# A change to a kernel

A Trainium2 kernel in raw Bass. Each change is traced through the code before it is run; then its result is given, and at the end why.

## The inputs

From the reference program:

~~~python
kernel_name = 'mk_gnn_ffn_d1_gnn_r32_29fac0'
~~~

The reference program's inputs, by name, type and shape:

~~~text
x: float32 [3125, 256]
src: int32 [50000]
dst: int32 [50000]
edge_weight: float32 [50000]
L0_gnn_W: float32 [256, 256]
L0_gnn_b: float32 [256]
L0_ffn_sW1: float32 [256, 256]
L0_ffn_sb1: float32 [256]
L0_ffn_sW2: float32 [256, 128]
L0_ffn_sb2: float32 [128]
L0_ffn_sW3: float32 [128, 256]
L0_ffn_sb3: float32 [256]
L0_ffn_eW1: float32 [4, 256, 128]
L0_ffn_eb1: float32 [4, 128]
L0_ffn_eW2: float32 [4, 128, 64]
L0_ffn_eb2: float32 [4, 64]
L0_ffn_eW3: float32 [4, 64, 256]
L0_ffn_eb3: float32 [4, 256]
L0_ffn_gW: float32 [256, 4]
L0_ffn_gb: float32 [4]
~~~

## The kernel

This version passes the check below. Parts that the changes do not touch are left out, as marked.

~~~python
from collections import namedtuple
from contextlib import ExitStack
import concourse.bass as bass
from concourse import mybir
P = 128
F32 = mybir.dt.float32
I32 = mybir.dt.int32
ALU = mybir.AluOpType
ACT = mybir.ActivationFunctionType
AX_X = mybir.AxisListType.X
LN_EPS = 1e-5
N_NODES, N_EDGES, D = 3125, 50000, 256
KD = D // P
N_TILES = -(-N_NODES // P)
TAIL = N_NODES - (N_TILES - 1) * P
PAIR = 2 * P
N_CHUNKS = -(-N_EDGES // P)
TAIL_EDGES = N_EDGES - (N_CHUNKS - 1) * P
STEP = 8
COLS = 392
# ... lines 21 to 23 left out
MARGIN = 28
G_TILES = 18
G_NODES = G_TILES * P
G_CHUNKS = -(-(G_NODES + MARGIN) // STEP)
SLOT = 32
TRIPLE = 3
BATCH = 12
QUADS = 3
N_BATCHES = -(-G_CHUNKS // BATCH)
# ... lines 33 to 39 stand in the diff
WIN = 5
HI = N_TILES
GROUP = 4
BLOCK = 16
STEPS_A, STEPS_B, LOOK = 7, 8, 12
THRESH = STEPS_A * STEPS_B
PADDED = 408
# ... lines 47 to 50 left out
DENSE = [Unit("D", 0, 18, 2, PAIR), Unit("D", 1, 20, 2, PAIR), Unit("D", 2, 22, 1, P),
         Unit("D", 3, 23, 2, P + TAIL)]
WINDOWS = [-(-u.tok // WIN) for u in DENSE]
LOADED = [-(-n // GROUP) * GROUP for n in WINDOWS]
REC0 = [sum(LOADED[:v]) for v in range(len(DENSE))]
N_WINDOWS = sum(LOADED)
assert N_EDGES == N_NODES * P // STEP and max(WINDOWS) < THRESH
def chunk_at(b, pos):
    order = [TRIPLE * g + i for i in range(TRIPLE) for g in range(4)]
    order = [j for j in order if b * BATCH + j < G_CHUNKS]
    return order[pos]
def batch_size(b):
    return min(BATCH, G_CHUNKS - b * BATCH)
def quad(b, i):
    return [(pos, chunk_at(b, pos)) for pos in range(batch_size(b)) if chunk_at(b, pos) % TRIPLE == i]
def batches_of(u):
    lo, hi = u.tile * P, u.tile * P + u.tok
    step = STEP * BATCH
    return [b for b in range(N_BATCHES) if step * b - BELOW < hi and step * b - BELOW + REACH > lo]
def users_of(b):
    return [u for u in GATHERED if b in batches_of(u)]
GROUPS = [(v, g) for v in range(len(DENSE)) for g in range(-(-WINDOWS[v] // GROUP))]
BLOCKS = [(v, t0, min(BLOCK, LOADED[v] - t0)) for v in range(len(DENSE))
          for t0 in range(0, LOADED[v], BLOCK)]
def block_of(v, g):
    return [(w, t0 // BLOCK) for w, t0, _ in BLOCKS].index((v, g * GROUP // BLOCK))
# ... lines 77 to 89 stand in the diff
        pieces += [("mult", v, h) for h in range(HI)]
    names = ("lin", "turn", "l1a", "l1b", "l1c", "l2", "tgt", "spr", "l3")
    waiting = {"G": list(GATHERED), "D": list(DENSE)}
# ... lines 93 to 95 left out
    def after(item, plus=0.0):
        return done[item] + plus if item in done else 1e9
    def quad_ready(b, i):
        t = gather[b, i]
        if i == 0 and b > 0:
            t = max(t, after(("quad", b - 1, QUADS - 1), 0.9))
        if i == 0 and b >= KEEP:
            t = max([t] + [after(("merge", u)) for u in users_of(b - KEEP)])
# ... lines 104 to 108 left out
    def start_ready(u):
        t = data_ready(u)
        return max(t, after(("lin", units[-1]), 0.8)) if units else t
    def step_ready(name, u):
        q = units.index(u)
        before = units[q - 1] if q else None
        def free(step, plus):
            return after((step, before), plus) if before else 0.0
        return {"lin": lambda: max(after(("merge", u), 0.9) if u.kind == "G" else 0.0, free("lin", 0.8)),
                "turn": lambda: max(after(("lin", u), 3.6), free("tgt", 0.6)),
                "l1a": lambda: max(after(("turn", u), 0.8), free("l2", 1.3)),
                "l1b": lambda: 0.0,
                "l1c": lambda: after(("l1a", u), 1.0),
                "l2": lambda: after(("l1c", u), 1.0),
                "tgt": lambda: after(("l1a", u), 5.0),
                "spr": lambda: max(after(("tgt", u), 0.6), free("l3", 0.8)),
                "l3": lambda: max(after(("spr", u), 1.0), after(("l2", u), 1.9))}[name]()
    def piece_ready(item):
# ... lines 127 to 133 stand in the diff
        if h:
            return 0.0
        t = after(("build", max(k for k, (w, g) in enumerate(GROUPS) if w == v)), 1.0)
        return max(t, after(("lin", DENSE[v - 1]))) if v else t
    def cost(item):
        name = item[0]
        if name in ("quad", "build"):
            return 0.5 if name == "quad" else 0.95
        u = DENSE[item[1]] if name == "mult" else item[1]
        half = u.tok / PAIR
        return {"mult": 0.86 * half, "merge": 0.5 * len(batches_of(u)), "lin": 1.72 * half,
                "turn": 0.44 * half, "l1a": 2.2 * half, "l1b": 1.75 * half, "l1c": 1.75 * half,
                "l2": 1.9 * half, "tgt": 0.25, "spr": 0.86 * half, "l3": 3.2 * half}[name]
    while quads or pieces or open_units or waiting["G"] or waiting["D"]:
        ready = []
        if quads:
            ready.append((quad_ready(*quads[0]), 0, ("quad",) + quads[0]))
        for rank, (u, left) in enumerate(open_units):
            ready.append((step_ready(left[0], u), 2 + rank, (left[0], u)))
        if len(open_units) < 2:
            for u in [waiting[kind][0] for kind in "DG" if waiting[kind]]:
                ready.append((start_ready(u), 1, ("merge" if u.kind == "G" else "lin", u)))
        if pieces:
            ready.append((piece_ready(pieces[0]), 9, pieces[0]))
        now = max(now, min(r[0] for r in ready))
        _, _, item = min((r for r in ready if r[0] <= now), key=lambda r: (r[1], r[0]))
        name, of = item[0], item[1]
        if name == "quad":
            quads.pop(0)
        elif name in ("build", "mult"):
            pieces.pop(0)
        elif of not in units:
# ... lines 166 to 172 left out
        begin, now = now, now + cost(item)
# ... lines 174 to 226 left out
def build(nc, x, src, src_tail, dst, dst_tail, nxt, nxt_tail, wgt, wgt_tail, rec, gnn_wt, gnn_b, sw1,
          ew1, b1, sw2, ew2, b2, sw3, ew3, b3, gate_w, gate_b, out, force_general=False):
    table = nc.dram_tensor("normalised_rows", [N_NODES, D], F32)
    assert UNITS[0].tok == PAIR and len(UNITS) == len(GATHERED) + len(DENSE)
    with ExitStack() as ctx:
        def sb(name, shape, dt=F32):
            return ctx.enter_context(nc.sbuf_tensor(name, shape, dt))
        def bank(name):
            return ctx.enter_context(nc.psum_tensor(name, [P, 512], F32))
        def sem(name):
            return ctx.enter_context(nc.semaphore(name))
        x_sb = sb("x_sb", [P, N_TILES, D])
        xn_all = sb("xn_all", [P, N_TILES, D])
        stats0 = sb("stats0", [P, N_TILES, 6])
        mv0 = sb("mv0", [P, N_TILES, 2])
# ... lines 242 to 254 stand in the diff
        dst_f = sb("dst_f", [P, PADDED])
        w_all = sb("w_all", [P, COLS])
        starts = sb("starts", [P, COLS])
        rel = sb("rel", [P, BASES, TRIPLE])
        posn = sb("posn", [P, N_BATCHES])
        faults = sb("faults", [P, 8])
        fault = sb("fault", [P, 1])
        worst = sb("worst", [1, 1])
        flag = sb("flag", [1, 1], I32)
        steps5 = sb("steps5", [P, THRESH])
        thresholds = sb("thresholds", [P, THRESH])
        smaller_n = sb("smaller_n", [P, len(DENSE), THRESH])
        begin_f = sb("begin_f", [P, len(DENSE), THRESH])
        begin_d = sb("begin_d", [P, THRESH])
        begin_i = sb("begin_i", [P, len(DENSE), THRESH], I32)
        rows = sb("rows", [P, ROW_SLOTS, D])
        select = sb("select", [P, RING, BATCH, SLOT])
        windows = sb("windows", [P, KEEP, D])
        place = sb("place", [P, KEEP, REACH])
        records = sb("records", [P, N_WINDOWS + GROUP, 3], I32)
        hi_i = sb("hi_i", [P, N_WINDOWS], I32)
        lo_i = sb("lo_i", [P, N_WINDOWS], I32)
# ... lines 277 to 279 left out
        low_1h = sb("low_1h", [P, RING, GROUP, P])
        high_1h = sb("high_1h", [P, RING, GROUP, HI])
        node_1h = sb("node_1h", [P, RING, GROUP, WIN])
        high_node = sb("high_node", [P, RING, GROUP, HI, WIN])
        dense = sb("dense", [P, HI, max(WINDOWS) * WIN])
# ... lines 285 to 290 stand in the diff
        top_row = sb("top_row", [P, P])
        ones = sb("ones", [P, P])
        before = sb("before", [P, E, E])
# ... lines 294 to 340 left out
        src_now = sb("src_now", [P, GEN], I32)
# ... lines 342 to 351 left out
            return t[:, :].rearrange("p (k n) -> p k n", k=2)
        LG = 0
# ... lines 354 to 362 stand in the diff
        s_filled = sem("s_filled")
        s_const = sem("s_const")
        s_stats0 = sem("s_stats0")
        s_var0 = sem("s_var0")
        s_std0 = sem("s_std0")
# ... lines 368 to 381 stand in the diff
        s_rel = sem("s_rel")
        s_posn = sem("s_posn")
        s_smaller = sem("s_smaller")
        s_smaller_n = sem("s_smaller_n")
        s_counted = sem("s_counted")
# ... lines 387 to 392 stand in the diff
        s_flag = sem("s_flag")
        s_table = sem("s_table")
        s_rows = [sem(f"s_rows{j}") for j in range(RING * QUADS)]
        s_used = [sem(f"s_used{j}") for j in range(RING * QUADS)]
# ... lines 397 to 401 left out
        s_records = [sem(f"s_records{i}") for i in range(len(BLOCKS))]
# ... lines 403 to 414 left out
        steps_of_unit = (
            "lin x1 stats var std rstd xn turned xt logits logit top low ex total inv gate gtop "
            "ahead tied tied_before glow gex order rank kept ktotal kinv mix mix_turned mixt "
            "h1a h1b h1 l2 h2 spread mixed end y").split()
# ... lines 419 to 422 left out
        s_gen_idx = sem("s_gen_idx")
        s_gen_rel = sem("s_gen_rel")
# ... lines 425 to 432 stand in the diff
            return [min(unit.tok - t * P, P) for t in range(unit.T)]
        def stores_of(unit):
# ... lines 435 to 438 left out
            return sum(unit.kind == "G" for unit in UNITS[:n])
        def rows_wait(b, i):
# ... lines 441 to 447 stand in the diff
                                 x[t0 * P:(t0 + n) * P, :].rearrange("(t p) d -> p t d", p=P)
                                 ).then_inc(s_x[g], 16)
# ... lines 450 to 461 stand in the diff
                v, t0, n = BLOCKS[i]
                if t0 == 0:
                    sp.wait_ge(s_begin_i, v + 1)
                with sp.Fori(0, n, GROUP) as t:
                    _, begins = nc.values_load_multi_w_load_instructions(
                        begin_i[0:1, v, bass.ds(t + t0, GROUP)], engines=[sp.engine], min_val=0,
                        max_val=N_EDGES - P)
                    for k, at in enumerate(begins):
                        sp.dma_start(records[:, bass.ds(t + (REC0[v] + t0 + k), 1), :].rearrange(
                            "p t c -> p (t c)"), rec[bass.ds(at, P), :]).then_inc(s_records[i], 16)
# ... lines 472 to 485 left out
            def store(n):
                unit = UNITS[n]
                sp.wait_ge(s["y"], n + 1)
                whole, at = unit.tok // P, unit.tile * P
                sp.dma_start(out[at:at + whole * P, :].rearrange("(t p) d -> p t d", p=P),
                             u.y[:, 0:whole, :]).then_inc(s_out, 16)
# ... lines 492 to 503 stand in the diff
                store(n)
            sp.wait_ge(s_out, 16 * stores_before(len(UNITS)))
            for i in range(len(BLOCKS)):
                sp.wait_ge(s_records[i], 16 * BLOCKS[i][2])
        @block.gpsimd
        def _(pool):
            pool.iota(starts[:, :], pattern=[[STEP, COLS]], base=-MARGIN, channel_multiplier=0,
# ... lines 511 to 523 left out
                               channel_multiplier=-64).then_inc(s_const, 1)
            pool.wait_ge(s_const, 6)
# ... lines 526 to 546 stand in the diff
                    for j in range(GEN):
                        pool.indirect_dma_start(
                            rows[:, j, :], None, table[:, :],
# ... lines 550 to 559 stand in the diff
                                rows[:, b % RING * BATCH + pos, :], None, table[:, :],
                                bass.IndirectOffsetOnAxis(ap=src_all[:, c:c + 1], axis=0)
                            ).then_inc(s_rows[slot], 16)
        @block.scalar
        def _(act):
# ... lines 565 to 592 stand in the diff
                act.activation(std0[0:r, t0:t0 + n], mv0[0:r, t0:t0 + n, 1], ACT.Sqrt,
                               bias=eps[0:r, :]).then_inc(s_std0, 1)
# ... lines 595 to 607 stand in the diff
                if b >= KEEP:
                    act.wait_ge(s_merged, 1 + max(unit.i for unit in users_of(b - KEEP)))
# ... lines 610 to 622 left out
            def copy_sums(n):
# ... lines 624 to 630 left out
                if n >= 2:
                    act.wait_ge(s["lin"], n - 1)
                act.activation(sums[n % 2][:, :, 0:unit.tok], by_half(from_ps)[:, :, 0:unit.tok],
                               ACT.Copy).then_inc(s_copied[unit.kind], 1)
            def deviation(q):
                T, n = UNITS[q].T, q + 1
                act.wait_ge(s["var"], n)
                act.activation(u.std[q % 2][:, 0:T], u.mv[q % 2][:, 0:T, 1], ACT.Sqrt,
                               bias=eps[:, :]).then_inc(s["std"], 1)
# ... lines 640 to 654 left out
            def relu1(q, k):
                tok, n = UNITS[q].tok, q + 1
                if k == 0 and q:
                    act.wait_ge(s["l2"], q)
# ... lines 659 to 664 left out
            def relu2(q):
                tok, n = UNITS[q].tok, q + 1
                act.wait_ge(s["l2"], n)
                if q:
                    act.wait_ge(s["end"], q)
                act.activation(u.h2[:, 0, 0:tok], u.hid_ps[1][:, 0:tok], ACT.Relu,
                               bias=b2_sb[:, 0:1])
# ... lines 672 to 676 left out
            act.wait_ge(s_flag, 1)
# ... lines 678 to 709 left out
        def _(pe):
            pe.wait_ge(s_pad, 2)
            pe.wait_ge(s_edge, 1)
            pe.matmul(u.tok_ps[:, 0:BASES], top_row[:, :],
                      dst_f[:, 0:BASES * TRIPLE:TRIPLE], start=True, stop=True).then_inc(s_base, 1)
            for v in range(len(DENSE)):
# ... lines 716 to 721 left out
            pe.wait_ge(s_flag, 1)
            def select_quad(b, i):
                if i == 0:
# ... lines 725 to 733 stand in the diff
                    g = j // TRIPLE
                    final = b * BATCH + j + 1 == G_CHUNKS or i == TRIPLE - 1
                    last = pe.matmul(window_ps[SLOT * g:SLOT * (g + 1), 0:D],
                                     select[:, b % RING, j, :],
                                     rows[:, b % RING * BATCH + pos, :], start=(i == 0), stop=final)
                last.then_inc(s_used[slot], 1)
            def merge(n):
                unit = UNITS[n]
                mine = batches_of(unit)
# ... lines 743 to 770 left out
            def multiply(v, h):
                if h == 0:
                    pe.wait_ge(s_build_copied, sum(w <= v for w, _ in GROUPS))
# ... lines 774 to 783 left out
            def linear(q, ready, count):
# ... lines 785 to 795 left out
                last.then_inc(s["lin"], 1)
            def turn(q):
# ... lines 798 to 826 left out
            def layer2(q):
# ... lines 828 to 836 left out
                last.then_inc(s["l2"], 1)
# ... lines 838 to 888 left out
            with pe.Else():
                for name, what, *more in ORDER["pe"]:
# ... lines 891 to 914 left out
                    elif name == "spr":
# ... lines 916 to 919 left out
        def _(dve):
# ... lines 921 to 923 left out
            dve.memset(dst_i[:, N_CHUNKS - 1:COLS], N_NODES - 1)
            dve.memset(nxt_i[:, N_CHUNKS - 1:COLS], N_NODES - 1)
            dve.memset(src_all[:, N_CHUNKS - 1:COLS], N_NODES - 1)
            dve.memset(w_all[:, N_CHUNKS - 1:COLS], 0.0)
            dve.memset(eps[:, :], LN_EPS)
# ... lines 929 to 939 stand in the diff
                r = P if n == 4 else TAIL
                dve.wait_ge(s_x[g], 16)
                for t in range(t0, t0 + n):
                    last = dve.bn_stats(stats0[0:r, t, :], x_sb[0:r, t, :])
                last.then_inc(s_stats0, 1)
                dve.wait_ge(s_stats0, g + 1)
                for t in range(t0, t0 + n):
                    last = dve.bn_aggr(mv0[0:r, t, :], stats0[0:r, t, :])
                last.then_inc(s_var0, 1)
            def reciprocals(g):
                t0, n = groups[g]
                r = P if n == 4 else TAIL
                dve.wait_ge(s_std0, g + 1)
                dve.reciprocal(rstd0[0:r, t0:t0 + n], std0[0:r, t0:t0 + n]).then_inc(s_rstd0, 1)
                dve.wait_ge(s_rstd0, g + 1)
# ... lines 955 to 967 stand in the diff
                                  ALU.mult).then_inc(s_steps5, 1)
            def count_smaller(v):
                first = DENSE[v].tile * P
                if v:
                    dve.wait_ge(s_smaller_n, v)
                else:
                    dve.wait_ge(s_edge, 1)
                    dve.wait_ge(s_steps5, 1)
                dve.tensor_scalar(thresholds[:, :], steps5[:, :], float(first), None,
                                  ALU.add).then_inc(s_smaller, 1)
                dve.wait_ge(s_smaller, 2 * v + 1)
                cols = dst_f[:, first // STEP - 4:PADDED]
                banded = bass.AP(cols.tensor, cols.offset,
                                 [list(cols.ap[0]), [STEPS_A * 0 + 5, STEPS_A], [0, STEPS_B], [1, LOOK]])
                limits = thresholds[:, :].rearrange("p (a b) -> p a b", a=STEPS_A).unsqueeze(3)
                dve.tensor_tensor(smaller[:, :, :].rearrange("p (a b) i -> p a b i", a=STEPS_A), banded,
                                  limits.to_broadcast([P, STEPS_A, STEPS_B, LOOK]),
                                  ALU.is_lt).then_inc(s_smaller, 1)
                dve.wait_ge(s_smaller, 2 * v + 2)
                dve.tensor_reduce(smaller_n[:, v, :], smaller[:, :, :], AX_X,
                                  ALU.add).then_inc(s_smaller_n, 1)
            def begin_windows(v):
                first = DENSE[v].tile * P
                skipped = float(P * (first // STEP - 4))
                dve.wait_ge(s_counted, v + 1)
                if v:
                    dve.wait_ge(s_begin, 3 * v)
                dve.scalar_tensor_tensor(
                    out=begin_f[:, v, :].rearrange("p (a b) -> p a b", a=STEPS_A),
                    in0=iota[:, 0:STEPS_A].unsqueeze(2).to_broadcast([P, STEPS_A, STEPS_B]),
                    scalar=float(P * 5),
                    in1=u.hid_ps[v % 2][:, v * THRESH:(v + 1) * THRESH].rearrange(
                        "p (a b) -> p a b", a=STEPS_A),
                    op0=ALU.mult, op1=ALU.add).then_inc(s_begin, 1)
                dve.wait_ge(s_begin, 3 * v + 1)
                dve.tensor_scalar(begin_i[:, v, :], begin_f[:, v, :], skipped, float(N_EDGES - P),
                                  ALU.add, ALU.min).then_inc(s_begin_i, 1)
                n = WINDOWS[v]
                dve.tensor_tensor(begin_d[:, 0:n], begin_f[:, v, 1:n + 1], begin_f[:, v, 0:n],
                                  ALU.subtract).then_inc(s_begin, 1)
                dve.wait_ge(s_begin, 3 * v + 2)
                dve.tensor_scalar(begin_d[:, 0:n], begin_d[:, 0:n], float(P), None,
                                  ALU.subtract).then_inc(s_begin, 1)
                dve.wait_ge(s_begin, 3 * v + 3)
                dve.tensor_reduce(faults[:, 3 + v:4 + v], begin_d[:, 0:n], AX_X, ALU.max)
            def edge_places():
                dve.wait_ge(s_base, 1)
                dve.tensor_tensor(rel[:, :, :], dst_f[:, 0:BASES * TRIPLE].rearrange(
                    "p (w t) -> p w t", t=TRIPLE),
                    u.tok_ps[:, 0:BASES].unsqueeze(2).to_broadcast([P, BASES, TRIPLE]),
                    ALU.subtract).then_inc(s_rel, 1)
                for g in range(4):
                    quarter = slice(SLOT * g, SLOT * (g + 1))
                    last = dve.tensor_scalar(
# ... lines 1022 to 1112 stand in the diff
                shape = [P, n, SLOT]
                dve.tensor_tensor(chosen, iota[:, 0:SLOT].unsqueeze(1).to_broadcast(shape),
                                  rel[:, :, :].rearrange("p w t -> p (w t)")[:, c].unsqueeze(
                                      2).to_broadcast(shape), ALU.is_equal).then_inc(s_match, 1)
                dve.wait_ge(s_match, b + 1)
                dve.tensor_tensor(chosen, chosen, w_all[:, c].unsqueeze(2).to_broadcast(shape),
                                  ALU.mult).then_inc(s_select, 1)
# ... lines 1120 to 1126 left out
            def split_records(i):
                v, t0, n = BLOCKS[i]
# ... lines 1129 to 1140 left out
                dve.scalar_tensor_tensor(out=wn_f[:, c], in0=wn_f[:, c], scalar=float(DENSE[v].tile * P),
                                         in1=steps5[:, t0:t0 + n], op0=ALU.subtract,
                                         op1=ALU.subtract).then_inc(s_parts, 1)
            def onehots(k):
# ... lines 1145 to 1148 left out
                if k >= RING:
                    dve.wait_ge(s_built, k - RING + 1)
# ... lines 1151 to 1159 left out
                dve.tensor_tensor(node, node, records[:, c, 2].bitcast(F32).unsqueeze(2).to_broadcast(
                    [P, n, WIN]), ALU.mult).then_inc(s_node_1h, 1)
# ... lines 1162 to 1165 left out
                dve.tensor_tensor(high_node[:, r, 0:n, :, :], high.unsqueeze(3).to_broadcast(both),
                                  node.unsqueeze(2).to_broadcast(both), ALU.mult).then_inc(s_onehot, 1)
            def add_bias(q):
                unit = UNITS[q]
                if q == 0:
                    dve.wait_ge(s_w, 16 * N_LOADS)
                    dve.wait_ge(s_normed, len(groups))
# ... lines 1173 to 1175 left out
            def residual(q):
                unit, T, n = UNITS[q], UNITS[q].T, q + 1
                dve.wait_ge(s_resid, n)
                dve.wait_ge(s["lin"], n)
# ... lines 1180 to 1183 left out
                dve.tensor_tensor(x1[:, 0:T, :], by_half(gathered_ps)[:, 0:T, :],
                                  x_sb[:, unit.tile:unit.tile + T, :], ALU.add).then_inc(s["x1"], 1)
# ... lines 1186 to 1193 left out
            def normalise(q):
                T, n, x1 = UNITS[q].T, q + 1, u.x1[q % 2]
                dve.wait_ge(s["std"], n)
                dve.reciprocal(u.rstd[q % 2][:, 0:T], u.std[q % 2][:, 0:T]).then_inc(s["rstd"], 1)
# ... lines 1198 to 1206 left out
            def route(q):
# ... lines 1208 to 1215 left out
                dve.tensor_reduce(u.top[R], u.logit[R], AX_X, ALU.max).then_inc(s["top"], 1)
                dve.wait_ge(s["top"], n)
                dve.tensor_tensor(u.low[R], u.logit[R], wide(u.top, T),
                                  ALU.subtract).then_inc(s["low"], 1)
            def rank(q):
# ... lines 1221 to 1224 left out
                dve.tensor_reduce(u.total[R], u.ex[R], AX_X, ALU.add).then_inc(s["total"], 1)
                dve.wait_ge(s["total"], n)
                dve.reciprocal(u.inv[R], u.total[R]).then_inc(s["inv"], 1)
                dve.wait_ge(s["inv"], n)
                dve.tensor_tensor(u.gate[R], u.ex[R], wide(u.inv, T), ALU.mult).then_inc(s["gate"], 1)
                dve.wait_ge(s["gate"], n)
                dve.tensor_reduce(u.gtop[R], u.gate[R], AX_X, ALU.max).then_inc(s["gtop"], 1)
# ... lines 1232 to 1235 left out
                dve.tensor_tensor(u.glow[R], u.gate[R], wide(u.gtop, T),
                                  ALU.subtract).then_inc(s["glow"], 1)
                dve.tensor_tensor(u.tied[R], b, a, ALU.is_equal).then_inc(s["tied"], 1)
                dve.wait_ge(s["tied"], n)
                dve.tensor_tensor(u.tied[R], u.tied[R],
                                  before[:, :, :].unsqueeze(1).to_broadcast(two),
                                  ALU.mult).then_inc(s["tied_before"], 1)
# ... lines 1243 to 1246 left out
                dve.tensor_reduce(u.rank[R], u.ahead[R], AX_X, ALU.add).then_inc(s["rank"], 1)
            def mix(q):
# ... lines 1249 to 1252 left out
                dve.scalar_tensor_tensor(out=u.kept[R], in0=u.rank[R], scalar=1.5, in1=u.gex[R],
                                         op0=ALU.is_lt, op1=ALU.mult).then_inc(s["kept"], 1)
                dve.wait_ge(s["kept"], n)
                dve.tensor_reduce(u.ktotal[R], u.kept[R], AX_X, ALU.add).then_inc(s["ktotal"], 1)
                dve.wait_ge(s["ktotal"], n)
                dve.reciprocal(u.kinv[R], u.ktotal[R]).then_inc(s["kinv"], 1)
# ... lines 1259 to 1261 left out
                dve.tensor_tensor(u.mix[:, 0:T, 0:E], u.kept[R], wide(u.kinv, T),
                                  ALU.mult).then_inc(s["mix"], 1)
# ... lines 1264 to 1270 left out
            def weigh(q):
# ... lines 1272 to 1274 left out
                dve.tensor_tensor(u.h2[:, 1:3, 0:tok], u.h2[:, 1:3, 0:tok],
                                  by_half(u.tok_ps)[:, :, 0:tok], ALU.mult).then_inc(s["mixed"], 1)
# ... lines 1277 to 1283 left out
            def fetch_sums(q):
                unit = UNITS[q]
                if q >= 2:
                    dve.wait_ge(s["lin"], q - 1)
                at = unit.tile * P
                dve.tensor_copy(sums[q % 2][:, :, 0:unit.tok],
                                agg_all[:, :, at:at + unit.tok]).then_inc(s_combined, 1)
            with dve.If(dve.value_load(flag[0:1, 0:1], min_val=0, max_val=1)):
                dve.wait_ge(s_src, 16 * 2)
                dve.wait_ge(s_table, 16 * len(groups))
                dve.memset(agg_all[:, :, :], 0.0).then_inc(s_gen_add, 1)
                with dve.Fori(0, COLS // GEN) as g:
                    dve.wait_ge(s_gen_add, g * N_TILES + 1)
                    c = bass.ds(g * GEN, GEN)
                    dve.tensor_copy(w_now[:, :], w_all[:, c])
                    dve.tensor_copy(rel_now[:, :], dst_f[:, c]).then_inc(s_gen_rel, 1)
                    dve.tensor_copy(src_now[:, :], src_all[:, c]).then_inc(s_gen_idx, 1)
                    with dve.Fori(0, N_TILES) as t:
# ... lines 1302 to 1304 left out
                        for j in range(GEN):
                            last = dve.tensor_scalar(gen_select[:, j, :], iota[:, 0:P],
                                                     rel_now[:, j:j + 1], w_now[:, j:j + 1],
                                                     ALU.is_equal, ALU.mult)
                        last.then_inc(s_gen_sel, 1)
                        dve.wait_ge(s_gen_sel, step)
                        dve.tensor_scalar(rel_now[:, :], rel_now[:, :], float(P), None,
                                          ALU.subtract).then_inc(s_gen_rel, 1)
# ... lines 1313 to 1316 left out
                dve.wait_ge(s_gen_add, (COLS // GEN) * N_TILES + 1)
# ... lines 1318 to 1357 left out
def kernel(x, src, dst, edge_weight, L0_gnn_W, L0_gnn_b, L0_ffn_sW1, L0_ffn_sb1, L0_ffn_sW2,
# ... lines 1359 to 1369 left out
    src, dst, edge_weight = np.asarray(src), np.asarray(dst), np.asarray(edge_weight)
# ... lines 1371 to 1395 left out
~~~

## The check

Each version is built for the chip and then run in the instruction-level simulator with its race detector on. The run must end, and the outputs must be finite and agree with the reference within bounds. A version can fail by a data race, a semaphore race, a deadlock, NaN or inf, wrong values, a read of memory that it has not written, or a refusal by the build. The simulator fills memory that was never written with NaN and refuses most reads of bytes that still belong to an earlier tile.

## Change 1, to the kernel above

~~~diff
--- before.py
+++ after.py
@@ -33,7 +33,6 @@
 BASES = 4 * N_BATCHES
 BELOW = MARGIN
 REACH = STEP * (BATCH - 1) + 2 * MARGIN + STEP
-RAW_BATCHES = 3
 RING = 3
 KEEP = 6
 ROW_SLOTS = RING * BATCH
@@ -77,13 +76,11 @@
 def schedule():
     orders = {n: [] for n in ("pe", "act", "dve")}
     done, units = {}, []
-    now, clock, gather = 42.0, 2.0, {}
+    now, clock, gather = 33.0, 36.0, {}
     quads = [(b, i) for b in range(N_BATCHES) for i in range(QUADS)]
     for b, i in quads:
-        if (b, i) == (RAW_BATCHES, 0):
-            clock = 48.0
         clock += 1.25 * len(quad(b, i))
-        gather[b, i] = clock + 3.0 if b >= RAW_BATCHES else 40.0
+        gather[b, i] = clock + 3.0
     pieces = []
     for v in range(len(DENSE)):
         pieces += [("build", k) for k, (w, g) in enumerate(GROUPS) if w == v]
@@ -127,7 +124,7 @@
         if item[0] == "build":
             k = item[1]
             v, g = GROUPS[k]
-            t = 24.0 + 0.65 * (REC0[v] + g // 4 * BLOCK + BLOCK)
+            t = 16.0 + 0.65 * (REC0[v] + g // 4 * BLOCK + BLOCK)
             t = max(t, after(("build", k - 1), 1.6)) if k else t
             return max(t, after(("mult", v - 1, HI - 1))) if v and g == 0 else t
         _, v, h = item
@@ -242,13 +239,7 @@
         std0 = sb("std0", [P, N_TILES])
         rstd0 = sb("rstd0", [P, N_TILES])
         shift0 = sb("shift0", [P, N_TILES])
-        row_stats = sb("row_stats", [P, ROW_SLOTS, 6])
-        row_mv = sb("row_mv", [P, ROW_SLOTS, 2])
-        row_std = sb("row_std", [P, ROW_SLOTS])
-        row_rstd = sb("row_rstd", [P, ROW_SLOTS])
-        row_shift = sb("row_shift", [P, ROW_SLOTS])
         eps = sb("eps", [P, 1])
-        src_first = sb("src_first", [P, RAW_BATCHES * BATCH], I32)
         src_all = sb("src_all", [P, COLS], I32)
         dst_i = sb("dst_i", [P, COLS], I32)
         nxt_i = sb("nxt_i", [P, COLS], I32)
@@ -285,6 +276,7 @@
         dense_flat = dense[:, :, :].rearrange("p h n -> p (h n)")
         away, wrong = dense_flat[:, 0:COLS], dense_flat[:, COLS:2 * COLS]
         smaller = dense_flat[:, 2 * COLS:2 * COLS + THRESH * LOOK].rearrange("p (n i) -> p n i", i=LOOK)
+        shifted = dense_flat[:, 4 * COLS:4 * COLS + G_CHUNKS]
         ident = sb("ident", [P, P])
         iota = sb("iota", [P, REACH])
         part = sb("part", [P, 1])
@@ -354,9 +346,9 @@
         MT = P
         groups = [(4 * g, 4) for g in range(6)] + [(N_TILES - 1, 1)]
         s_x = [sem(f"s_x{g}") for g in range(len(groups))]
-        s_first_src = sem("s_first_src")
         s_edges = sem("s_edges")
         s_nxt = sem("s_nxt")
+        s_wgt = sem("s_wgt")
         s_src = sem("s_src")
         s_w = sem("s_w")
         s_pad = sem("s_pad")
@@ -368,14 +360,6 @@
         s_rstd0 = sem("s_rstd0")
         s_shift0 = sem("s_shift0")
         s_normed = sem("s_normed")
-        s_normed_v = sem("s_normed_v")
-        s_row_stats = sem("s_row_stats")
-        s_row_var = sem("s_row_var")
-        s_row_std = sem("s_row_std")
-        s_row_rstd = sem("s_row_rstd")
-        s_row_shift = sem("s_row_shift")
-        s_row_normed = sem("s_row_normed")
-        s_row_normed_v = sem("s_row_normed_v")
         s_edge = sem("s_edge")
         s_steps5 = sem("s_steps5")
         s_base = sem("s_base")
@@ -387,6 +371,8 @@
         s_begin = sem("s_begin")
         s_begin_i = sem("s_begin_i")
         s_check = sem("s_check")
+        s_top_row = sem("s_top_row")
+        s_faults = sem("s_faults")
         s_fault = sem("s_fault")
         s_fault_t = sem("s_fault_t")
         s_worst = sem("s_worst")
@@ -425,8 +411,6 @@
         s_gen_sel = sem("s_gen_sel")
         s_gen_sum = sem("s_gen_sum")
         s_gen_add = sem("s_gen_add")
-        ACT_TILES = (3, 3, 3, 2, 2, 2, 1)
-        ACT_ROWS = 10
         N_LOADS = 13
         block = ctx.enter_context(nc.Block())
         def rows_of(unit):
@@ -441,7 +425,6 @@
             return 16 * sum(len(quad(c, i)) for c in range(b % RING, b + 1, RING))
         @block.sync
         def _(sp):
-            sp.dma_start(src_first[:, :], src[:, 0:RAW_BATCHES * BATCH]).then_inc(s_first_src, 16)
             for g, (t0, n) in enumerate(groups):
                 if n == 4:
                     sp.dma_start(x_sb[:, t0:t0 + n, :],
@@ -450,12 +433,12 @@
                     if g == 0:
                         sp.dma_start(dst_i[:, 0:N_CHUNKS - 1], dst).then_inc(s_edges, 16)
                     if g == 1:
-                        sp.dma_start(w_all[:, 0:N_CHUNKS - 1], wgt).then_inc(s_edges, 16)
                         sp.dma_start(nxt_i[:, 0:N_CHUNKS - 1], nxt).then_inc(s_nxt, 16)
                 else:
                     sp.wait_ge(s_pad, 1)
                     sp.dma_start(x_sb[0:TAIL, t0, :], x[t0 * P:N_NODES, :]).then_inc(s_x[g], 16)
             sp.dma_start(src_all[:, 0:N_CHUNKS - 1], src).then_inc(s_src, 16)
+            sp.dma_start(w_all[:, 0:N_CHUNKS - 1], wgt).then_inc(s_wgt, 16)
             def load(dst_ap, src_ap):
                 sp.dma_start(dst_ap, src_ap).then_inc(s_w, 16)
             def load_records(i):
@@ -492,12 +475,13 @@
                 if whole < unit.T:
                     sp.dma_start(out[N_NODES - TAIL:N_NODES, :],
                                  u.y[0:TAIL, whole, :]).then_inc(s_out, 16)
-            load_records(0)
+            for i in range(4):
+                load_records(i)
             load_weights()
             stored = 0
-            for i in range(1, len(BLOCKS)):
+            for i in range(4, len(BLOCKS)):
                 load_records(i)
-                if i in (3, 5, 7, 8, 9):
+                if i in (5, 7, 8, 9):
                     store(stored)
                     stored += 1
             for n in range(stored, len(UNITS)):
@@ -526,21 +510,31 @@
             pool.affine_select(out=owner[:, :, :], in_=owner[:, :, :], compare_op=ALU.is_ge,
                                fill=0.0, base=63, pattern=[[-P, 2], [-1, P]],
                                channel_multiplier=64).then_inc(s_const, 1)
-            pool.wait_ge(s_first_src, 16)
-            for b in range(RAW_BATCHES):
-                for i in range(QUADS):
-                    for pos, j in quad(b, i):
-                        c = b * BATCH + j
-                        pool.indirect_dma_start(
-                            rows[:, b * BATCH + pos, :], None, x[:, :],
-                            bass.IndirectOffsetOnAxis(ap=src_first[:, c:c + 1], axis=0)
-                        ).then_inc(s_rows[b * QUADS + i], 16)
+            cols = slice(0, N_CHUNKS)
+            pool.wait_ge(s_edge, 1)
+            pool.tensor_tensor(away[:, cols], dst_f[:, cols], starts[:, cols],
+                               ALU.subtract).then_inc(s_check, 1)
+            pool.wait_ge(s_nxt, 16 * 2)
+            pool.tensor_copy(wrong[:, cols], nxt_i[:, cols]).then_inc(s_check, 1)
+            pool.wait_ge(s_check, 1)
+            pool.tensor_scalar(away[:, cols], away[:, cols], MARGIN + 3.5, None,
+                               ALU.subtract).then_inc(s_check, 1)
+            pool.wait_ge(s_check, 2)
+            pool.tensor_tensor(wrong[:, cols], dst_f[:, cols], wrong[:, cols],
+                               ALU.subtract).then_inc(s_check, 1)
+            pool.wait_ge(s_check, 3)
+            pool.tensor_tensor(away[:, cols], away[:, cols], away[:, cols],
+                               ALU.mult).then_inc(s_check, 1)
+            pool.wait_ge(s_rel, 1)
+            pool.tensor_scalar(shifted[:, :], rel[:, :, :].rearrange("p w t -> p (w t)")[:, 0:G_CHUNKS],
+                               (SLOT - 1) / 2, None, ALU.subtract).then_inc(s_check, 1)
+            pool.wait_ge(s_check, 6)
+            pool.tensor_tensor(shifted[:, :], shifted[:, :], shifted[:, :],
+                               ALU.mult).then_inc(s_check, 1)
             pool.wait_ge(s_src, 16 * 2)
             pool.wait_ge(s_table, 16 * len(groups))
             pool.wait_ge(s_flag, 1)
             with pool.If(pool.value_load(flag[0:1, 0:1], min_val=0, max_val=1)):
-                pool.wait_ge(s_row_normed, RAW_BATCHES)
-                pool.wait_ge(s_row_normed_v, RAW_BATCHES)
                 with pool.Fori(0, COLS // GEN) as g:
                     pool.wait_ge(s_gen_idx, g + 1)
                     pool.sem_inc(s_held["pool"], 1)
@@ -550,10 +544,11 @@
                             bass.IndirectOffsetOnAxis(ap=src_now[:, j:j + 1], axis=0)
                         ).then_inc(s_gen_rows[j], 16)
             with pool.Else():
-                for b in range(RAW_BATCHES, N_BATCHES):
+                for b in range(N_BATCHES):
                     for i in range(QUADS):
                         slot = b % RING * QUADS + i
-                        pool.wait_ge(s_used[slot], b // RING)
+                        if b >= RING:
+                            pool.wait_ge(s_used[slot], b // RING)
                         for pos, j in quad(b, i):
                             c = b * BATCH + j
                             pool.indirect_dma_start(
@@ -565,28 +560,17 @@
             last_chunk = slice(N_CHUNKS - 1, N_CHUNKS)
             act.wait_ge(s_pad, 1)
             act.dma_start(dst_i[0:TAIL_EDGES, last_chunk], dst_tail).then_inc(s_edges, 16)
-            act.dma_start(w_all[0:TAIL_EDGES, last_chunk], wgt_tail).then_inc(s_edges, 16)
+            act.dma_start(w_all[0:TAIL_EDGES, last_chunk], wgt_tail).then_inc(s_wgt, 16)
             act.dma_start(nxt_i[0:TAIL_EDGES, last_chunk], nxt_tail).then_inc(s_nxt, 16)
             act.dma_start(src_all[0:TAIL_EDGES, last_chunk], src_tail).then_inc(s_src, 16)
             def store_table(g):
                 t0, n = groups[g]
                 act.wait_ge(s_normed, g + 1)
-                act.wait_ge(s_normed_v, min(g + 1, 6))
                 if n == 4:
                     act.dma_start(table[t0 * P:(t0 + n) * P, :].rearrange("(t p) d -> p t d", p=P),
                                   xn_all[:, t0:t0 + n, :]).then_inc(s_table, 16)
                 else:
                     act.dma_start(table[t0 * P:N_NODES, :], xn_all[0:TAIL, t0, :]).then_inc(s_table, 16)
-            def normalise_rows(b):
-                c = slice(b * BATCH, (b + 1) * BATCH)
-                act.wait_ge(s_row_var, b + 1)
-                act.activation(row_std[:, c], row_mv[:, c, 1], ACT.Sqrt,
-                               bias=eps[:, :]).then_inc(s_row_std, 1)
-                act.wait_ge(s_row_shift, b + 1)
-                for j in range(b * BATCH, b * BATCH + ACT_ROWS):
-                    last = act.activation(rows[:, j, :], rows[:, j, :], ACT.Identity,
-                                          bias=row_shift[:, j:j + 1], scale=row_rstd[:, j:j + 1])
-                last.then_inc(s_row_normed, 1)
             for g, (t0, n) in enumerate(groups):
                 r = P if n == 4 else TAIL
                 act.wait_ge(s_var0, g + 1)
@@ -595,13 +579,11 @@
                 if g:
                     store_table(g - 1)
                 act.wait_ge(s_shift0, g + 1)
-                for t in range(t0, t0 + ACT_TILES[g]):
+                for t in range(t0, t0 + n):
                     last = act.activation(xn_all[0:r, t, :], x_sb[0:r, t, :], ACT.Identity,
                                           bias=shift0[0:r, t:t + 1], scale=rstd0[0:r, t:t + 1])
                 last.then_inc(s_normed, 1)
             store_table(len(groups) - 1)
-            for b in range(RAW_BATCHES):
-                normalise_rows(b)
             def copy_windows(b):
                 full = P if batch_size(b) == BATCH else SLOT * len(quad(b, 0))
                 act.wait_ge(s_used[b % RING * QUADS + QUADS - 1], b // RING + 1)
@@ -725,9 +707,6 @@
                     pe.wait_ge(s_select, b + 1)
                     if b:
                         pe.wait_ge(s_windows, b)
-                    if b < RAW_BATCHES:
-                        pe.wait_ge(s_row_normed, b + 1)
-                        pe.wait_ge(s_row_normed_v, b + 1)
                 slot = b % RING * QUADS + i
                 pe.wait_ge(s_rows[slot], rows_wait(b, i))
                 for pos, j in quad(b, i):
@@ -929,11 +908,11 @@
             dve.memset(xn_all[:, N_TILES - 1, :], 0.0)
             dve.memset(x_sb[:, N_TILES - 1, :], 0.0).then_inc(s_pad, 1)
             dve.memset(dst_f[:, N_CHUNKS:PADDED], FAR)
-            dve.memset(top_row[:, :], 0.0).then_inc(s_check, 1)
+            dve.memset(top_row[:, :], 0.0).then_inc(s_top_row, 1)
             dve.memset(ones[:, :], 1.0)
             dve.memset(faults[:, :], -1.0)
             dve.memset(u.mix[:, :, :], 1.0)
-            dve.wait_ge(s_check, 1)
+            dve.wait_ge(s_top_row, 1)
             dve.memset(top_row[0:1, :], 1.0).then_inc(s_pad, 1)
             def statistics(g):
                 t0, n = groups[g]
@@ -955,13 +934,8 @@
                 dve.scalar_tensor_tensor(out=shift0[0:r, t0:t0 + n], in0=mv0[0:r, t0:t0 + n, 0],
                                          scalar=-1.0, in1=rstd0[0:r, t0:t0 + n],
                                          op0=ALU.mult, op1=ALU.mult).then_inc(s_shift0, 1)
-                for t in range(t0 + ACT_TILES[g], t0 + n):
-                    last = dve.tensor_scalar(xn_all[:, t, :], x_sb[:, t, :], mv0[:, t, 0:1],
-                                             rstd0[:, t:t + 1], ALU.subtract, ALU.mult)
-                if n > ACT_TILES[g]:
-                    last.then_inc(s_normed_v, 1)
             def edge_floats():
-                dve.wait_ge(s_edges, 16 * 4)
+                dve.wait_ge(s_edges, 16 * 2)
                 dve.tensor_copy(dst_f[:, 0:N_CHUNKS], dst_i[:, 0:N_CHUNKS]).then_inc(s_edge, 1)
                 dve.wait_ge(s_const, 3)
                 dve.tensor_scalar(steps5[:, :], iota[:, 0:THRESH], float(WIN), None,
@@ -1022,91 +996,60 @@
                         posn[quarter, :], u.tok_ps[quarter, g:BASES:4], part[quarter, :],
                         float(BELOW - SLOT * g), ALU.add, ALU.add)
                 last.then_inc(s_posn, 1)
-                dve.scalar_tensor_tensor(out=away[:, 0:N_CHUNKS], in0=dst_f[:, 0:N_CHUNKS], scalar=MARGIN + 3.5,
-                                         in1=starts[:, 0:N_CHUNKS], op0=ALU.subtract,
-                                         op1=ALU.subtract).then_inc(s_check, 1)
-                dve.wait_ge(s_rel, 1)
-                dve.tensor_scalar(wrong[:, 0:G_CHUNKS],
-                                  rel[:, :, :].rearrange("p w t -> p (w t)")[:, 0:G_CHUNKS],
-                                  (SLOT - 1) / 2, None, ALU.subtract).then_inc(s_check, 1)
                 dve.wait_ge(s_posn, 1)
                 dve.scalar_tensor_tensor(out=posn[:, :], in0=iota[:, 0:N_BATCHES],
                                          scalar=-float(STEP * BATCH), in1=posn[:, :],
                                          op0=ALU.mult, op1=ALU.add).then_inc(s_posn, 1)
-                dve.wait_ge(s_check, 2)
-                dve.tensor_reduce(faults[:, 0:1], away[:, 0:N_CHUNKS], AX_X, ALU.max, apply_absolute_value=True)
-                dve.wait_ge(s_check, 3)
-                dve.tensor_reduce(faults[:, 1:2], wrong[:, 0:G_CHUNKS], AX_X, ALU.max,
-                                  apply_absolute_value=True).then_inc(s_check, 1)
-                dve.wait_ge(s_nxt, 16 * 2)
-                dve.wait_ge(s_check, 4)
-                dve.tensor_copy(away[:, 0:N_CHUNKS], nxt_i[:, 0:N_CHUNKS]).then_inc(s_check, 1)
-                dve.wait_ge(s_check, 5)
-                dve.tensor_tensor(wrong[:, 0:N_CHUNKS], dst_f[:, 0:N_CHUNKS], away[:, 0:N_CHUNKS],
-                                  ALU.subtract).then_inc(s_check, 1)
-                dve.wait_ge(s_check, 6)
-                dve.tensor_reduce(faults[:, 2:3], wrong[:, 0:N_CHUNKS], AX_X, ALU.max).then_inc(s_check, 1)
-                dve.tensor_scalar(faults[:, 0:1], faults[:, 0:1], MARGIN + 3.5, None, ALU.subtract)
-                dve.tensor_scalar(faults[:, 1:2], faults[:, 1:2], (SLOT - 1) / 2, None,
-                                  ALU.subtract).then_inc(s_check, 1)
+            def edge_faults():
+                dve.wait_ge(s_check, 7)
+                dve.tensor_reduce(faults[:, 0:1], away[:, 0:N_CHUNKS], AX_X, ALU.max)
+                dve.tensor_reduce(faults[:, 1:2], shifted[:, :], AX_X, ALU.max)
+                dve.tensor_reduce(faults[:, 2:3], wrong[:, 0:N_CHUNKS], AX_X,
+                                  ALU.max).then_inc(s_faults, 1)
+                dve.wait_ge(s_faults, 1)
+                dve.tensor_scalar(faults[:, 0:1], faults[:, 0:1], (MARGIN + 3.5) ** 2, None, ALU.subtract)
+                dve.tensor_scalar(faults[:, 1:2], faults[:, 1:2], ((SLOT - 1) / 2) ** 2, None,
+                                  ALU.subtract).then_inc(s_faults, 1)
             def choose_path():
-                dve.wait_ge(s_check, 8)
+                dve.wait_ge(s_faults, 2)
                 dve.tensor_reduce(fault[:, :], faults[:, :], AX_X, ALU.max).then_inc(s_fault, 1)
                 dve.wait_ge(s_fault_t, 1)
                 dve.tensor_reduce(worst[:, :], u.mid_ps[0:1, 0:P], AX_X, ALU.max).then_inc(s_worst, 1)
                 dve.wait_ge(s_worst, 1)
                 dve.tensor_scalar(flag[:, :], worst[:, :], -1.0e9 if force_general else 0.25, None,
                                   ALU.is_gt).then_inc(s_flag, 1)
-            def row_statistics(b):
-                c = slice(b * BATCH, (b + 1) * BATCH)
-                for i in range(QUADS):
-                    dve.wait_ge(s_rows[b * QUADS + i], rows_wait(b, i))
-                    for pos, _ in quad(b, i):
-                        j = b * BATCH + pos
-                        last = dve.bn_stats(row_stats[:, j, :], rows[:, j, :])
-                last.then_inc(s_row_stats, 1)
-                dve.wait_ge(s_row_stats, b + 1)
-                for j in range(b * BATCH, (b + 1) * BATCH):
-                    last = dve.bn_aggr(row_mv[:, j, :], row_stats[:, j, :])
-                last.then_inc(s_row_var, 1)
-            def row_shifts(b):
-                c = slice(b * BATCH, (b + 1) * BATCH)
-                dve.wait_ge(s_row_std, b + 1)
-                dve.reciprocal(row_rstd[:, c], row_std[:, c]).then_inc(s_row_rstd, 1)
-                dve.wait_ge(s_row_rstd, b + 1)
-                dve.scalar_tensor_tensor(out=row_shift[:, c], in0=row_mv[:, c, 0], scalar=-1.0,
-                                         in1=row_rstd[:, c], op0=ALU.mult,
-                                         op1=ALU.mult).then_inc(s_row_shift, 1)
-                for j in range(b * BATCH + ACT_ROWS, (b + 1) * BATCH):
-                    last = dve.tensor_scalar(rows[:, j, :], rows[:, j, :], row_mv[:, j, 0:1],
-                                             row_rstd[:, j:j + 1], ALU.subtract, ALU.mult)
-                last.then_inc(s_row_normed_v, 1)
             statistics(0)
             edge_floats()
             count_smaller(0)
             statistics(1)
+            reciprocals(0)
             begin_windows(0)
-            reciprocals(0)
             statistics(2)
             reciprocals(1)
             edge_places()
-            for g in range(3, len(groups)):
-                statistics(g)
-                reciprocals(g - 1)
-                if g < 6:
-                    count_smaller(g - 2)
-                    begin_windows(g - 2)
-            reciprocals(len(groups) - 1)
-            row_statistics(0)
+            statistics(3)
+            reciprocals(2)
+            count_smaller(1)
+            statistics(4)
+            reciprocals(3)
+            begin_windows(1)
+            statistics(5)
+            reciprocals(4)
+            count_smaller(2)
+            statistics(6)
+            reciprocals(5)
+            reciprocals(6)
+            count_smaller(3)
+            begin_windows(2)
+            edge_faults()
+            begin_windows(3)
             choose_path()
-            row_shifts(0)
-            for b in range(1, RAW_BATCHES):
-                row_statistics(b)
-                row_shifts(b)
             def selectors(b):
                 if b >= RING:
                     for i in range(QUADS):
                         dve.wait_ge(s_used[b % RING * QUADS + i], b // RING)
+                elif b == 0:
+                    dve.wait_ge(s_wgt, 16 * 2)
                 n = batch_size(b)
                 c = slice(b * BATCH, b * BATCH + n)
                 chosen = select[:, b % RING, 0:n, :]
~~~

### Trace

1. Hunks in the diff's order:
   - Constants: `RAW_BATCHES` goes.
   - `schedule()`: `now`, `clock`, gather times and the build time 24.0→16.0 change, so the issue orders change.
   - Buffers: `row_*` and `src_first` go; `shifted` is added, a view of `dense`.
   - Semaphores: `s_first_src`, `s_normed_v` and `s_row_*` go; `s_wgt`, `s_top_row` and `s_faults` come.
   - SP: `w_all` load moves late onto `s_wgt`; `load_records(0..3)` precede the weights; stores start at i = 5.
   - Pool: raw gathers go; seven elementwise instructions on `away`, `wrong` and `shifted` come, counted on `s_check`. All batches gather from `table`.
   - ACT: takes every tile of the normalisation; tail weights go on `s_wgt`.
   - PE: waits on the `s_row_normed` pair go.
   - DVE: `top_row` uses `s_top_row`; edge checks become `edge_faults`; the preamble calls are reordered; `selectors(0)` waits for `s_wgt`.

2. Space and aliasing. `COLS` = 392, so `away` is 0:392 and `wrong` is 392:784. `smaller` starts at 784 and has 56*12 = 672 elements, ending at 1456. `G_CHUNKS` = ceil(2332/8) = 292, so `shifted` is 1568:1860. `dense` holds 25*52*5 = 6500 elements per partition. Pool can therefore write the first two and `shifted` while DVE uses `smaller`, with no overlap. SBUF use only falls.

3. Pool chain. `s_check` now counts only Pool's seven increments: away 1, wrong copy 2, away shift 3, wrong subtract 4, away square 5, shifted 6, shifted square 7. The waits are 1, 2, 3 and 6, each placed before the consumer of that result. Can instruction 2 meet the wait for 1? The Trainium skill describes each Q7 core as FIFO and an instruction as complete only when all eight cores are, so increment 1 precedes increment 2. Operands are SBUF only: `dst_f` after `s_edge`, `nxt_i` after 32 on `s_nxt`, `rel` after `s_rel`. `starts` comes from Pool's own iota, ahead of `pool.wait_ge(s_const, 6)`; its increment line is left out. No PSUM operand reaches Pool. Closed by these waits.

4. Arithmetic of the checks. Before, |dst − starts − 31.5| was compared with 31.5. Now the square is compared with 992.25. At 31.5 the difference is 0, at 32.5 it is 64, and the flag threshold is 0.25. For `shifted` the bound is 15.5 squared, 240.25, where the next half-integer 16.5 gives 32. The decision is the same.

5. Raw rows removed. Does a wait remain on a removed increment? Those printed on `s_normed_v`, `s_row_normed` and `s_row_normed_v` all go with their producers. `store_table` waits `s_normed >= g + 1`, and ACT now writes all of `t0..t0+n` before that increment. Pool gathers only after `s_table` reaches 16*7, `s_src` 32 and `s_flag` 1. For b = 0, 1, 2 the row slots are fresh, and for b = 3 slot 0 waits `s_used[0] >= 1`. PE waits `s_rows[slot]` for the matching total. This closes.

6. Late weights. `selectors(0)` waits 32 on `s_wgt` before multiplying by `w_all`, and later selectors follow on DVE. The general branch copies `w_all` after `s_src` and `s_table` only, with no printed `s_wgt` wait. That is a gap, but only on the branch taken when `flag` is 1.

7. Counting order. DVE runs `count_smaller(0)`, `begin_windows(0)`, `count_smaller(1)`, `begin_windows(1)`, `count_smaller(2)`, `count_smaller(3)`, `begin_windows(2)`, `edge_faults`, `begin_windows(3)`, `choose_path`. Can PE overwrite a count bank while DVE reads it? `begin_windows` reads `u.hid_ps[v % 2]`. PE's count for v = 2 uses the results of `count_smaller(2)`, which follows `begin_windows(0)`; v = 3 follows `begin_windows(1)` likewise. PE's count lines are left out, but the data dependence needs `smaller_n` of that v. `begin_windows(2)` reads bank 0 while PE may count v = 3 into bank 1. No printed line gives a conflict.

8. `begin_d` reuse. `begin_windows(3)` overwrites `begin_d`, last read by the reduce of v = 2. Between them `edge_faults` raises `s_faults` on DVE and waits for 1, which comes after that reduce in the FIFO. This closes.

9. The fault vector. `begin_windows(v)` ends with `dve.tensor_reduce(faults[:, 3 + v:4 + v], begin_d[:, 0:n], AX_X, ALU.max)`, with no increment. For v = 0, 1, 2 later DVE increments are waited on. For v = 3 the reduce writes `faults[:, 6:7]`, and the next DVE lines are `dve.wait_ge(s_faults, 2)` and `dve.tensor_reduce(fault[:, :], faults[:, :], AX_X, ALU.max)`, which reads all eight columns. Does that wait cover the write? `s_faults` reaches 1 and 2 inside `edge_faults`, both issued before `begin_windows(3)`. The last waits inside `begin_windows(3)` are `s_begin >= 10, 11, 12`, and 12 comes from the subtraction of `P`, which precedes the reduce. So no wait that covers the write stands before the read.

10. Does queue order on DVE save it? The Trainium skill's Vector page states that the drain does not make a same-engine read-after-write safe, and that a statistic from `tensor_reduce` used as the next op's per-partition scalar operand was read stale in every trial. The instructions are adjacent engine ops with only a satisfied wait between them. The kernel guards its other printed dependences of this kind, for example `s_faults >= 1` before the `tensor_scalar` on `faults`.

11. How the old order escaped. There `begin_windows(3)` ran at g = 5, and `statistics(6)` then waited on `s_stats0 >= 7`, raised by DVE after that reduce. `choose_path` came later still. The new call order removes every such increment and wait.

12. Remaining: SP stores. `BLOCKS` has 4 + 4 + 2 + 3 = 13 entries. Stores now follow loads 5, 7, 8 and 9, later than the former 3, 5, 7, 8, 9, so each store has at least as many records loaded ahead of it. The new unit order depends on schedule lines left out, so a cycle is neither shown nor excluded.

13. Weighing. The unordered write of `faults[:, 6:7]` and read of `faults` lie on the path that every run takes, before the flag is produced and before any branch. The missing `s_wgt` wait is conditional, and the store order is only a remote possibility. Stale data there would probably be −1.0 from the memset and give the same flag, so values would likely survive; the race detector is the expected first failure.

Verdict before the run: it fails with a data race (chance of passing: 8 in 100).

### Result

The version failed with a data race.

~~~text
RaceCondition: Single-core race (core 0)
READ(faults) without proper synchronization with prior op WRITE(faults) which is DVE instruction #125, but this READ is only synchronized with DVE instructions through #124.
Prior Instruction I-6096 : DVE TensorReduce wait:S[s_begin]>=12 out=[dt.float32@faults_set+6:[[8, 128], [1, 1]]] in=[dt.float32@begin_d_set:[[56, 128], [1, 37]]] op=AluOpType.max axis=AxisListType.X 
Current Instruction I-6098 : DVE TensorReduce wait:S[s_faults]>=2 out=[dt.float32@fault_set:[[1, 128], [1, 1]]] in=[dt.float32@faults_set:[[8, 128], [1, 8]]] op=AluOpType.max axis=AxisListType.X  update:S[s_fault]++1
~~~

## Trying a fix

Step 9 found this: I-6096 is the reduce ending `begin_windows(3)`, DVE #125; I-6098 is the `faults` read in `choose_path`, synchronized only through #124. Calling `begin_windows(3)` before `edge_faults` lets `s_faults` cover it. Step 6's missing `s_wgt` wait is added too.

~~~diff
--- before.py
+++ after.py
@@ -1042,6 +1042,6 @@
             count_smaller(3)
             begin_windows(2)
+            begin_windows(3)
             edge_faults()
-            begin_windows(3)
             choose_path()
             def selectors(b):
@@ -1235,4 +1235,5 @@
                 dve.wait_ge(s_src, 16 * 2)
                 dve.wait_ge(s_table, 16 * len(groups))
+                dve.wait_ge(s_wgt, 16 * 2)
                 dve.memset(agg_all[:, :, :], 0.0).then_inc(s_gen_add, 1)
                 with dve.Fori(0, COLS // GEN) as g:
~~~

Both `s_faults` increments now follow the reduce into `faults[:, 6:7]`, so the wait for 2 covers it. `begin_d` stays guarded: the wait for `s_begin` 10 follows the reduce of v = 2. No count or buffer changes, and Pool's chain does not depend on the swapped calls. The added `s_wgt` wait has two unconditional producers. What remains is a hidden second fault, likely in the store order or the new schedule. Chance of passing: 77 in 100.

The patched version failed with a data race.

~~~text
RaceCondition: Single-core race (core 0)
READ(flag) without proper synchronization with prior op WRITE(flag) which is DVE instruction #128, but this READ is only synchronized with DVE instructions through #127.
Prior Instruction I-6102 : DVE TensorScalarPtr wait:S[s_worst]>=1 out=[dt.int32@flag_set:[[1, 1], [1, 1]]] in=[dt.float32@worst_set:[[1, 1], [1, 1]], 0.25] op0=AluOpType.is_gt reverse0=False op1=AluOpType.bypass reverse1=False apply_transpose=False is_tensor_scalar_addr=False is_scalar_tensor_tensor=False is_tensor_tensor_scan=False negate_second_output=False  update:S[s_flag]++1
Current Instruction I-6104 : DVE TensorLoad out=[R[DVE_tmp_load_flag_6103]] in=[dt.int32@flag_set:[[1, 1], [1, 1]]] 
~~~

### A second try, on top of the first

The first race is gone, and another that it hid now shows. In the message, DVE #128 is I-6102, the `tensor_scalar` ending `choose_path`; it writes `flag` and raises `s_flag`. I-6104 is the load of `flag` for `dve.If`, synchronized only through #127, the reduce into `worst` counted on `s_worst`. Before the change, `row_statistics(1)` ran after `choose_path` and waited for `s_row_stats` >= 2, which DVE raised after the write of `flag`. The change removed those calls, and no wait stands between write and load. DVE needs a wait for `s_flag` >= 1. Directly before `dve.If` it covers both branches. The printed `pool.If` already has such a wait before it, and ACT and PE each print `wait_ge(s_flag, 1)`.

~~~diff
--- before.py
+++ after.py
@@ -1232,4 +1232,5 @@
                 dve.tensor_copy(sums[q % 2][:, :, 0:unit.tok],
                                 agg_all[:, :, at:at + unit.tok]).then_inc(s_combined, 1)
+            dve.wait_ge(s_flag, 1)
             with dve.If(dve.value_load(flag[0:1, 0:1], min_val=0, max_val=1)):
                 dve.wait_ge(s_src, 16 * 2)
~~~

The wait for `s_flag` >= 1 is met by the instruction that writes `flag`, DVE #128, issued earlier on the same queue, so it orders the load and cannot block forever. Counts and space are unchanged. The branch bodies have not been reached by the detector yet: left-out lines could hold another ordering that the removed row calls supplied, or a cycle from the new schedule and store order. That is the main risk. Chance of passing: 76 in 100.

The patched version passed the check.

The run confirms that the two orders suffice in the simulator; the patched version was not run on a chip. Both races are cured by real completion waits. The swap gives up an overlap: the checks of `edge_faults()` now come behind the wait for `s_counted` >= 4. No run tested the `s_wgt` wait alone, so it is not proven. The second fault was not where the first forecast looked for it.

## Why change 1 failed

The Trainium skill's VectorE page gives the rule for both races: DVE's drain does not make a same-engine read-after-write safe. The cover used here is a wait between the write and its reader, on an increment raised by the write itself or by a later DVE instruction; the wait for `s_faults` >= 2 stood after the write in the failing version, but earlier instructions had already met it. In the first kernel `statistics(6)` waited for `s_stats0` >= 7 after the reduce into `faults`. The load of `flag` was covered as early as `row_shifts(0)`, whose wait for `s_row_rstd` >= 1 is met by a later DVE reciprocal.

A chip could read the old -1.0 and miss a fault of the last unit. With inputs that have no fault the flag would likely be the same (not run).

The trace in hindsight. The forecast was right. Steps 9 to 11 decided it. Step 7 rests on left-out PE lines, step 12 on left-out schedule lines, and the stale-value remark of step 13 is likely but not run. Step 6's doubt about `w_all` in the general branch was met with a wait, but no run showed a race there.

The trace missed the second fault, which the first try's run showed: `value_load(flag...)` on DVE had no wait after `choose_path()` once the `row_shifts` calls were gone. Step 10's remark that the kernel guards its other printed dependences of this kind overlooks this one. The patched version adds `dve.wait_ge(s_flag, 1)` there.

To carry over. When a change reorders or deletes calls on VectorE, check for each write, counted or not, that some later wait still covers it before its reader, because a wait inside a moved or deleted call may have been its only cover.
